# A change to a kernel

A Trainium2 kernel in Tile. Each change is traced through the code before it is run; then its result is given, and at the end why.

## The inputs

From the reference program:

~~~python
kernel_name = 'mk_seq_preln_d1_jaxref_r4_4589a2'
~~~

The reference program's inputs, by name, type and shape:

~~~text
L0_attn_hidden_states: float32 [4, 512, 512]
L0_attn_Wq: float32 [512, 1024]
L0_attn_Wk: float32 [512, 1024]
L0_attn_Wv: float32 [512, 2048]
L0_attn_Wg: float32 [512, 2048]
L0_attn_Ws: float32 [512, 1024]
L0_attn_Wo: float32 [2048, 512]
L0_attn_g_norm_weight: float32 [128]
L0_ffn_gate_w: float32 [512, 1536]
L0_ffn_up_w: float32 [512, 1536]
L0_ffn_down_w: float32 [1536, 512]
L0_ffn_gate_scale: float32 [1536]
L0_ffn_up_scale: float32 [1536]
L0_ffn_down_scale: float32 [512]
~~~

## The kernel

This version passes the check below.

~~~python
from contextlib import ExitStack
import concourse.bass as bass
import concourse.tile as tile
from concourse import mybir
from concourse._compat import with_exitstack
from concourse.masks import make_identity
F32 = mybir.dt.float32
F32R = mybir.dt.float32r
I32 = mybir.dt.int32
AF = mybir.ActivationFunctionType
ALU = mybir.AluOpType
AX = mybir.AxisListType
P = 128
EPS = 1e-5
@with_exitstack
def kernel_body(
    ctx: ExitStack,
    tc: tile.TileContext,
    x: bass.AP,
    Wq: bass.AP,
    Wk: bass.AP,
    Wv: bass.AP,
    Wg: bass.AP,
    Ws: bass.AP,
    Wo: bass.AP,
    g_norm: bass.AP,
    gate_w: bass.AP,
    up_w: bass.AP,
    down_w: bass.AP,
    gate_scale: bass.AP,
    up_scale: bass.AP,
    down_scale: bass.AP,
    out: bass.AP,
):
    nc = tc.nc
    B, T, D = x.shape
    DK = M = 64
    DV = 128
    H = Wq.shape[1] // DK
    FF = gate_w.shape[1]
    NT = T // P
    KC = D // P
    HG = 2
    NG = H // HG
    HM = HG * M
    HV = HG * DV
    TH = T // 2
    NH = NT * HG
    NFC = FF // P
    QSCALE = DK ** -0.5
    const = ctx.enter_context(tc.tile_pool(name="const", bufs=1))
    resid = ctx.enter_context(tc.tile_pool(name="resid", bufs=1))
    xpool = ctx.enter_context(tc.tile_pool(name="xpool", bufs=2))
    one = ctx.enter_context(tc.tile_pool(name="one", bufs=1))
    two = ctx.enter_context(tc.tile_pool(name="two", bufs=2))
    dram = ctx.enter_context(tc.tile_pool(name="dram", bufs=1, space=bass.MemoryType.DRAM))
    ps1 = ctx.enter_context(tc.tile_pool(name="ps1", bufs=1, space=bass.MemoryType.PSUM))
    ps2 = ctx.enter_context(tc.tile_pool(name="ps2", bufs=2, space=bass.MemoryType.PSUM))
    ps3 = ctx.enter_context(tc.tile_pool(name="ps3", bufs=3, space=bass.MemoryType.PSUM))
    turn = [0]
    def bank(name, n=None):
        if n is None:
            n = turn[0]
            turn[0] = (n + 1) % 3
        return ps1.tile([P, 512], F32, tag=f"bank{n}", name=name)
    ident = const.tile([P, P], F32, tag="ident", name="ident")
    make_identity(nc, ident)
    tri = const.tile([P, P], F32, tag="tri", name="tri")
    nc.gpsimd.memset(tri, 1.0)
    nc.gpsimd.affine_select(
        out=tri,
        in_=tri,
        compare_op=ALU.is_ge,
        fill=0.0,
        base=0,
        pattern=[[1, P]],
        channel_multiplier=-1,
    )
    mhalf = const.tile([P, NH], F32, tag="mhalf", name="mhalf")
    nc.gpsimd.memset(mhalf, -0.5)
    dsc = const.tile([P, D], F32, tag="dsc", name="dsc")
    NS = 2 * NFC + 1
    srow = const.tile([NS, P], F32, tag="srow", name="srow")
    scol = const.tile([P, NS], F32, tag="scol", name="scol")
    gwh = const.tile([P, 1], F32, tag="gwh", name="gwh")
    def load_scales():
        nc.gpsimd.dma_start(dsc, down_scale.partition_broadcast(P))
        nc.gpsimd.dma_start(srow[0:NFC, :], gate_scale.rearrange("(c p) -> c p", p=P))
        nc.gpsimd.dma_start(srow[NFC : 2 * NFC, :], up_scale.rearrange("(c p) -> c p", p=P))
        nc.gpsimd.dma_start(srow[2 * NFC : NS, :], g_norm.rearrange("(c p) -> c p", p=P))
    def scale_columns():
        pt = bank("ps_scol")
        nc.tensor.transpose(pt[:, :NS], srow, ident[:NS, :NS])
        nc.vector.tensor_copy(scol, pt[:, :NS])
        nc.vector.tensor_scalar_mul(gwh, scol[:, 2 * NFC : NS], 0.5)
    DELTA = 2.0 ** -12
    UNDER = 1.0 - 2.0 ** -13
    MATRICES = {"s": (Ws, HM), "k": (Wk, HM), "q": (Wq, HM), "v": (Wv, 2 * HV), "g": (Wg, HV)}
    wt = {}
    split = {}
    wo = {}
    work = []
    def other():
        if work:
            work.pop(0)[1]()
    def need(key):
        while any(name == key for name, _ in work):
            other()
    RAW = 1024
    raw, to_fetch = [], []
    for g in range(NG):
        names = [nm for nm in MATRICES if nm != "v" or g % 2 == 1 or g == 0]
        for nm in names:
            n = g if nm != "v" else 0 if g == 0 else (g + 1) // 2
            if nm != "v" or n < NG // 2:
                parts = max(1, KC * MATRICES[nm][1] // RAW)
                to_fetch += [(nm, n, part, KC // parts) for part in range(parts)]
    fetched = [0]
    def fetch():
        if to_fetch:
            nm, g, part, chunks = to_fetch.pop(0)
            src, width = MATRICES[nm]
            tag = f"raw{fetched[0] % 2}"
            fetched[0] += 1
            w = one.tile([P, RAW], F32, tag=tag, name=f"raw_{nm}_{g}_{part}")[:, : chunks * width]
            rows = src[part * chunks * P : (part + 1) * chunks * P, g * width : (g + 1) * width]
            nc.sync.dma_start(
                w.rearrange("p (c n) -> p c n", c=chunks), rows.rearrange("(c p) n -> p c n", p=P)
            )
            raw.append(w)
    def load_matrix(nm, g, first):
        width = MATRICES[nm][1]
        w = one.tile([P, 3, KC * width], F32R, tag=f"w_{nm}", name=f"w_{nm}_{g}")
        wt[nm] = w
        if not first:
            nc.sync.dma_start(w.bitcast(F32), split[nm, g])
            return
        scale = QSCALE if nm == "q" else 1.0
        pieces = KC * width // 512
        def source(n):
            per = min(pieces, RAW // 512)
            return raw[n // per - done[0]][:, n % per * 512 : (n % per + 1) * 512]
        done = [0]
        def high(n):
            nc.scalar.mul(w[:, 0, n * 512 : (n + 1) * 512], source(n), UNDER * scale)
        def rest(n):
            cols = slice(n * 512, (n + 1) * 512)
            hi, lo = w[:, 0, cols].bitcast(F32), w[:, 1, cols].bitcast(F32)
            if scale == 1.0:
                nc.vector.tensor_tensor(w[:, 1, cols], source(n), hi, ALU.subtract)
            else:
                nc.vector.scalar_tensor_tensor(
                    w[:, 1, cols], source(n), scale, hi, ALU.mult, ALU.subtract
                )
            nc.vector.scalar_tensor_tensor(w[:, 2, cols], hi, DELTA, lo, ALU.mult, ALU.subtract)
            if (n + 1) * 512 % RAW == 0 or n + 1 == pieces:
                raw.pop(0)
                done[0] += 1
                fetch()
            if n + 1 == pieces:
                split[nm, g] = dram.tile(
                    [P, 3, KC * width], F32, tag=f"split_{nm}_{g}", name=f"split_{nm}_{g}"
                )
                nc.sync.dma_start(split[nm, g], w.bitcast(F32))
        def step(n):
            if n + 1 < pieces:
                high(n + 1)
            rest(n)
        work.append((nm, lambda: high(0)))
        work.extend((nm, lambda n=n: step(n)) for n in range(pieces))
    def load_wo(g):
        wo[g] = one.tile([P, HG, D], F32, tag="w_o", name=f"w_o_{g}")
        nc.sync.dma_start(wo[g], Wo[g * HV : (g + 1) * HV, :].rearrange("(c p) n -> p c n", p=P))
    x1 = [resid.tile([P, NT, D], F32, tag=f"x1_{b}", name=f"x1_{b}") for b in range(B)]
    xs = {}
    def layernorm(b, which, n_bank=None):
        src = x1[b]
        dst = [
            xpool.tile([P, KC, T], F32R, tag=f"xs{i}", name=f"xs{which}_{b}_{i}")
            for i in range(4 - which)
        ]
        xs[b] = dst
        stats = two.tile([P, NT, 6], F32, tag="stats", name=f"stats{which}_{b}")
        mv = two.tile([P, NT, 2], F32, tag="mv", name=f"mv{which}_{b}")
        rstd = two.tile([P, NT], F32, tag="rstd", name=f"rstd{which}_{b}")
        xn, pts = {}, {}
        def measure(n):
            nc.vector.bn_stats(stats[:, n, :], src[:, n, :])
            nc.vector.bn_aggr(mv[:, n, :], stats[:, n, :])
            nc.vector.tensor_scalar_add(rstd[:, n : n + 1], mv[:, n, 1:2], EPS)
            nc.gpsimd.tensor_tensor(rstd[:, n : n + 1], rstd[:, n : n + 1], mhalf[:, n : n + 1], ALU.pow)
        def normalise(n):
            xn[n] = two.tile([P, D], F32, tag="xn", name=f"xn{which}_{b}_{n}")
            nc.vector.tensor_scalar(
                xn[n], src[:, n, :], mv[:, n, 0:1], rstd[:, n : n + 1], ALU.subtract, ALU.mult
            )
        def transposes(n):
            pt = bank(f"ps_xn{which}_{b}_{n}", n_bank).rearrange("p (c t) -> p c t", c=KC)
            for c in range(KC):
                nc.tensor.transpose(pt[:, c, :], xn[n][:, c * P : (c + 1) * P], ident)
            hi = dst[0][:, :, n * P : (n + 1) * P]
            if which == 1:
                nc.scalar.mul(hi, pt, UNDER)
            else:
                nc.scalar.copy(hi, pt)
            pts[n] = pt
        def parts(n):
            cols = slice(n * P, (n + 1) * P)
            hi, lo = dst[0][:, :, cols].bitcast(F32), dst[1][:, :, cols]
            nc.vector.tensor_tensor(lo, pts[n], hi, ALU.subtract)
            if which == 1:
                nc.vector.scalar_tensor_tensor(
                    dst[2][:, :, cols], lo.bitcast(F32), -1.0 / DELTA, hi, ALU.mult, ALU.add
                )
                nc.scalar.mul(lo, lo.bitcast(F32), 1.0 / DELTA)
        steps = [lambda n=n: measure(n) for n in range(NT)]
        steps.insert(2, lambda: normalise(0))
        steps.insert(4, lambda: normalise(1))
        for n in range(NT):
            steps.append(lambda n=n: transposes(n))
            if n + 2 < NT:
                steps.append(lambda n=n: normalise(n + 2))
            steps.append(lambda n=n: parts(n))
        return steps
    steps = []
    def next_steps(count=1):
        for _ in range(min(count, len(steps))):
            steps.pop(0)()
    QMAX = 464.0
    BIG = 3.0e38
    rounded = [
        dram.tile([P, 3, D], F32, tag=f"rounded_{c}", name=f"rounded_{c}") for c in range(NFC)
    ]
    to_round = [(c, m) for c in range(NFC) for m in range(3)]
    staged = []
    def stage():
        if to_round:
            c, m = to_round.pop(0)
            cols = slice(c * P, (c + 1) * P)
            w = one.tile([P, D], F32, tag="raw0", name=f"qw_{c}_{m}")
            if m < 2:
                src = (gate_w, up_w)[m][:, cols].rearrange("(c p) n -> p c n", p=P)
                nc.sync.dma_start(w.rearrange("p (c n) -> p c n", n=P), src)
            else:
                nc.sync.dma_start(w, down_w[cols, :])
            staged.append((c, m, w))
    def quantize():
        got = {}
        def first():
            c, m, w = got["w"] = staged.pop(0)
            at = one.tile([P, 2, D], F32, tag="raw1", name=f"q_{c}_{m}")
            a, t = got["a"], got["t"] = at[:, 0, :], at[:, 1, :]
            nc.vector.tensor_scalar(t.bitcast(I32), w.bitcast(I32), 0x7FFFFFFF, None, ALU.bitwise_and)
            nc.vector.tensor_scalar(a.bitcast(I32), w.bitcast(I32), 0x7F800000, None, ALU.bitwise_and)
        def second():
            a, t = got["a"], got["t"]
            nc.vector.tensor_scalar(t, t, QMAX, BIG, ALU.is_gt, ALU.mult)
            nc.vector.scalar_tensor_tensor(a, a, 2.0 ** -6, t, ALU.max, ALU.max)
        def third():
            (c, m, w), a, t = got["w"], got["a"], got["t"]
            nc.vector.scalar_tensor_tensor(t, a, 1.5 * 2.0 ** 20, w, ALU.mult, ALU.add)
            nc.vector.scalar_tensor_tensor(w, a, -1.5 * 2.0 ** 20, t, ALU.mult, ALU.add)
            nc.sync.dma_start(rounded[c][:, m, :], w)
            stage()
        return [first, second, third]
    def products(nm, c, col0, low):
        width = MATRICES[nm][1]
        return wt[nm][:, low, c * width + col0 : c * width + col0 + P]
    class Projection:
        def __init__(self, nm, b, col0, name):
            self.nm, self.b, self.col0, self.name = nm, b, col0, name
        def main(self, to):
            self.p = ps3.tile([P, T], F32, tag="proj", name=f"ps_{self.name}")
            for i in range(2):
                for c in range(KC):
                    nc.tensor.matmul(
                        self.p, products(self.nm, c, self.col0, i), xs[self.b][i][:, c, :],
                        start=(i == 0 and c == 0), stop=(i == 1 and c == KC - 1),
                    )
            self.to = to
            nc.scalar.mul(to, self.p, 1.0 + DELTA)
        def mixed(self):
            self.m = ps3.tile([P, T], F32, tag="proj", name=f"ps_{self.name}_m")
            for c in range(KC):
                nc.tensor.matmul(
                    self.m, products(self.nm, c, self.col0, 2), xs[self.b][2][:, c, :],
                    start=(c == 0), stop=(c == KC - 1),
                )
            nc.vector.tensor_tensor(self.to, self.to, self.m, ALU.subtract)
    def project(nm, b, name, to):
        p = Projection(nm, b, 0, name)
        p.main(to)
        p.mixed()
    def project_v(b, n, name, to):
        p = ps3.tile([P, 2 * HV], F32, tag="proj", name=f"ps_{name}")
        m = ps3.tile([P, 2 * HV], F32, tag="proj", name=f"ps_{name}_m")
        for dst, which in ((p, (0, 1)), (m, (2,))):
            for i in which:
                for c in range(KC):
                    nc.tensor.matmul(
                        dst,
                        xs[b][i][:, c, n * P : (n + 1) * P],
                        wt["v"][:, i, c * 2 * HV : (c + 1) * 2 * HV],
                        start=(i == which[0] and c == 0),
                        stop=(i == which[-1] and c == KC - 1),
                    )
            if dst is p:
                nc.scalar.mul(to, p, 1.0 + DELTA)
        nc.vector.tensor_tensor(to, to, m, ALU.subtract)
    def transpose_4(src, name):
        pt = bank(name).rearrange("p (n t) -> p n t", n=NT)
        for n in range(NT):
            s = src[:, n, :] if len(src.shape) == 3 else src[:, n * P : (n + 1) * P]
            nc.tensor.transpose(pt[:, n, :], s, ident)
        return pt
    def diagonal_blocks(lT, rT, name):
        pa = [bank(f"ps_{name}_{h}").rearrange("p (n t) -> p n t", n=NT) for h in range(HG)]
        for n in range(NT):
            cols = slice(n * P, (n + 1) * P)
            for h in range(HG):
                rows = slice(h * M, (h + 1) * M)
                nc.tensor.matmul(pa[h][:, n, :], lT[rows, cols], rT[rows, cols], start=True, stop=True)
        blocks = []
        for h in range(HG):
            a = one.tile([P, NT, P], F32, tag=f"a{h}", name=f"{name}_{h}")
            nc.vector.tensor_tensor(a, pa[h], tri.unsqueeze(1).to_broadcast([P, NT, P]), ALU.mult)
            blocks.append(a)
        return blocks
    def states(left, right, right0, width, name):
        pt = bank(name)[:, : (NT - 1) * width].rearrange("p (n w) -> p n w", w=width)
        for n in range(NT - 1):
            for h in range(HG):
                nc.tensor.matmul(
                    pt[h * M : (h + 1) * M, n, :],
                    left[:, n, h * M : (h + 1) * M],
                    right[:, n, right0 + h * width : right0 + (h + 1) * width],
                    start=True,
                    stop=True,
                )
        return pt
    def add_up(state, pt):
        nc.vector.tensor_copy(state[:, 0, :], pt[:, 0, :])
        for n in range(1, NT - 1):
            nc.vector.tensor_tensor(state[:, n, :], pt[:, n, :], state[:, n - 1, :], ALU.add)
    both_v = {}
    class Heads:
        def __init__(self, g, b):
            self.u, self.g, self.b = f"{g}_{b}", g, b
            self.v0 = g % 2 * HV
        def slots(self):
            self.eT = one.tile([P, T], F32, tag="eT", name=f"eT_{self.u}")
            project("s", self.b, f"s_{self.u}", self.eT)
            nc.vector.tensor_scalar(self.eT, self.eT, 32.0, -32.0, ALU.min, ALU.max)
            nc.scalar.activation(self.eT, self.eT, AF.Exp)
            self.rzT = one.tile([P, T], F32, tag="rzT", name=f"rzT_{self.u}")
        def keys(self):
            self.kT = one.tile([P, T], F32, tag="kT", name=f"kT_{self.u}")
            project("k", self.b, f"k_{self.u}", self.kT)
        def queries(self):
            self.qT = one.tile([P, T], F32, tag="qT", name=f"qT_{self.u}")
            project("q", self.b, f"q_{self.u}", self.qT)
        def values(self, n):
            if n == 0:
                both_v[self.b] = two.tile([P, NT, 2 * HV], F32, tag="v", name=f"v_{self.u}")
            project_v(self.b, n, f"v_{self.u}_{n}", both_v[self.b][:, n, :])
        def running_sum(self, half):
            cols = slice(half * TH, (half + 1) * TH)
            first = 0.0 if half == 0 else self.rzT[:, TH - 1 : TH]
            nc.vector.tensor_tensor_scan(
                self.rzT[:, cols], self.eT[:, cols], self.eT[:, cols], first, ALU.add, ALU.max
            )
        def inverse(self, n):
            cols = slice(n * P, (n + 1) * P)
            nc.vector.reciprocal(self.rzT[:, cols], self.rzT[:, cols])
        def turn_e(self):
            pt = transpose_4(self.eT, f"ps_e_{self.u}")
            self.e = one.tile([P, NT, HM], F32, tag="e", name=f"e_{self.u}")
            nc.scalar.copy(self.e, pt)
        def turn_k(self):
            pt = transpose_4(self.kT, f"ps_kn_{self.u}")
            self.kn = one.tile([P, NT, HM], F32, tag="kn", name=f"kn_{self.u}")
            nc.scalar.copy(self.kn, pt)
        def key_states(self):
            pt = states(self.kn, self.e, 0, M, f"ps_sk_{self.u}")
            self.sk = one.tile([P, NT - 1, M], F32, tag="sk", name=f"sk_{self.u}")
            add_up(self.sk, pt)
        def query_key(self):
            self.a = diagonal_blocks(self.kT, self.qT, f"a_{self.u}")
        def slot_scores(self):
            pok = ps2.tile([P, T], F32, tag="acc", name=f"ps_ok_{self.u}")
            for n in range(1, NT):
                cols = slice(n * P, (n + 1) * P)
                for h in range(HG):
                    rows = slice(h * M, (h + 1) * M)
                    nc.tensor.matmul(
                        pok[rows, cols], self.sk[rows, n - 1, :], self.qT[rows, cols],
                        start=(n == 1), stop=False,
                    )
            for n in range(NT):
                for h in range(HG):
                    rows = slice(h * M, (h + 1) * M)
                    nc.tensor.matmul(
                        pok[rows, n * P : (n + 1) * P],
                        self.e[:, n, rows],
                        self.a[h][:, n, :],
                        start=False,
                        stop=(n == NT - 1),
                    )
            self.okT = one.tile([P, T], F32, tag="kn", name=f"okT_{self.u}")
            nc.vector.tensor_tensor(self.okT, pok, self.rzT, ALU.mult)
        def softmax(self):
            pt = transpose_4(self.okT, f"ps_okn_{self.u}")
            pt = pt.rearrange("p n (h m) -> p (n h) m", m=M)
            mx = two.tile([P, NH], F32, tag="mx", name=f"mx_{self.u}")
            nc.vector.tensor_reduce(mx, pt, AX.X, ALU.max)
            nc.vector.tensor_scalar_mul(mx, mx, -1.0)
            self.ok = one.tile([P, NH, M], F32, tag="ok", name=f"ok_{self.u}")
            self.sm = two.tile([P, NH], F32, tag="sm", name=f"sm_{self.u}")
            for j in range(NH):
                nc.scalar.activation(
                    self.ok[:, j, :], pt[:, j, :], AF.Exp, bias=mx[:, j : j + 1],
                    accum_out=self.sm[:, j : j + 1],
                )
        def value_states(self):
            pt = states(self.e, both_v[self.b], self.v0, DV, f"ps_sv_{self.u}")
            self.sv = one.tile([P, NT - 1, DV], F32, tag="sv", name=f"sv_{self.u}")
            add_up(self.sv, pt)
        def slot_weights(self):
            ok = self.ok.rearrange("p (n h) m -> p n (h m)", h=HG)
            pt = transpose_4(ok, f"ps_w_{self.u}")
            self.wT = one.tile([P, T], F32, tag="kn", name=f"wT_{self.u}")
            nc.vector.tensor_tensor(self.wT, pt.rearrange("p n t -> p (n t)"), self.rzT, ALU.mult)
            nc.vector.scalar_tensor_tensor(self.sm, self.sm, EPS, self.sm, ALU.mult, ALU.mult)
        def weight_slot(self):
            self.bb = diagonal_blocks(self.eT, self.wT, f"b_{self.u}")
        def read_out(self):
            po = [
                ps2.tile([P, NT, DV], F32, tag="acc", name=f"ps_ov_{self.u}_{h}") for h in range(HG)
            ]
            for n in range(1, NT):
                for h in range(HG):
                    rows = slice(h * M, (h + 1) * M)
                    nc.tensor.matmul(
                        po[h][:, n, :],
                        self.wT[rows, n * P : (n + 1) * P],
                        self.sv[rows, n - 1, :],
                        start=(n == 1),
                        stop=False,
                    )
            for h in range(HG):
                for n in range(NT):
                    nc.tensor.matmul(
                        po[h][:, n, :],
                        self.bb[h][:, n, :],
                        both_v[self.b][:, n, self.v0 + h * DV : self.v0 + (h + 1) * DV],
                        start=False,
                        stop=(n == NT - 1),
                    )
            self.og = one.tile([P, HG, NT, DV], F32, tag="og", name=f"og_{self.u}")
            rs = two.tile([P, HG, NT], F32, tag="rs", name=f"rs_{self.u}")
            for h in range(HG):
                for n in range(NT):
                    nc.scalar.activation(
                        self.og[:, h, n, :], po[h][:, n, :], AF.Square, accum_out=rs[:, h, n : n + 1]
                    )
            nc.vector.scalar_tensor_tensor(
                rs, rs, 1.0 / DV, self.sm.rearrange("p (n h) -> p h n", h=HG), ALU.mult, ALU.add
            )
            nc.gpsimd.tensor_tensor(rs, rs, mhalf.rearrange("p (h n) -> p h n", h=HG), ALU.pow)
            for h in range(HG):
                for n in range(NT):
                    nc.scalar.activation(
                        self.og[:, h, n, :], po[h][:, n, :], AF.Copy, scale=rs[:, h, n : n + 1]
                    )
        def gate_main(self, h):
            if h == 0:
                self.sg = one.tile([P, HG, T], F32, tag="sg", name=f"sg_{self.u}")
            self.pg = Projection("g", self.b, h * DV, f"g_{self.u}_{h}")
            self.pg.main(self.sg[:, h, :])
        def gate_mixed(self, h):
            self.pg.mixed()
        def gate_silu(self, h):
            th = one.tile([P, T], F32, tag="th", name=f"th_{self.u}_{h}")
            nc.scalar.activation(th, self.sg[:, h, :], AF.Tanh, scale=0.5)
            nc.vector.scalar_tensor_tensor(
                self.sg[:, h, :], th, 1.0, self.sg[:, h, :], ALU.add, ALU.mult
            )
        def turn_output(self, h):
            if h == 0:
                self.oT = one.tile([P, HG, T], F32, tag="oT", name=f"oT_{self.u}")
            pt = transpose_4(self.og[:, h], f"ps_oT_{self.u}_{h}")
            nc.vector.scalar_tensor_tensor(
                self.oT[:, h, :], pt.rearrange("p n t -> p (n t)"), gwh, self.sg[:, h, :],
                ALU.mult, ALU.mult,
            )
        def project_output(self, n):
            pp = ps3.tile([P, D], F32, tag="proj", name=f"ps_o_{self.u}_{n}")
            for h in range(HG):
                nc.tensor.matmul(
                    pp,
                    self.oT[:, h, n * P : (n + 1) * P],
                    wo[self.g][:, h, :],
                    start=(h == 0),
                    stop=(h == HG - 1),
                )
            to = x1[self.b][:, n, :]
            nc.vector.tensor_tensor(to, to, pp, ALU.add)
    def attention(g, b, before, load):
        X = Heads(g, b)
        even = g % 2 == 0
        def output(n):
            if before:
                before.project_output(n)
        need("s")
        X.slots()
        load("s")
        if before:
            before.turn_output(0)
        other()
        need("k")
        X.keys()
        X.running_sum(0)
        load("k")
        if before:
            before.turn_output(1)
        need("q")
        X.queries()
        X.running_sum(1)
        X.inverse(0)
        load("q")
        X.turn_e()
        X.inverse(1)
        X.turn_k()
        next_steps()
        if even:
            need("v")
            X.values(0)
        else:
            output(0)
        X.inverse(2)
        X.key_states()
        if even:
            X.values(1)
        other()
        X.query_key()
        X.inverse(3)
        next_steps()
        if even:
            X.values(2)
            X.values(3)
            load("v")
        else:
            output(1)
        other()
        X.slot_scores()
        next_steps()
        X.value_states()
        other()
        need("g")
        X.gate_main(0)
        X.softmax()
        X.gate_mixed(0)
        other()
        output(0 if even else 2)
        next_steps()
        X.gate_main(1)
        X.slot_weights()
        X.gate_silu(0)
        X.gate_mixed(1)
        load("g")
        if even:
            output(1)
            other()
            output(2)
        next_steps()
        X.weight_slot()
        other()
        X.gate_silu(1)
        output(3)
        load("o")
        next_steps()
        other()
        X.read_out()
        next_steps(2)
        other()
        other()
        return X
    PLACES = (
        ["w_s", "w_k", "w_q", "w_v", "w_v", "w_v", "w_v", "w_g", "w_g", "xs2", "v", "xs2"]
    )
    SHARED = {"w_v": 4, "w_g": 2}
    fw = {}
    shared = {}
    def load_ffn(c):
        tag = PLACES[c]
        if tag in SHARED:
            if tag not in shared:
                w = one.tile([P, SHARED[tag], 3, D], F32R, tag=tag, name=f"wf_{c}")
                shared[tag] = [w[:, i] for i in range(SHARED[tag])]
            w = shared[tag].pop(0)
        else:
            pool = {"xs2": xpool, "v": two}.get(tag, one)
            w = pool.tile([P, 3, D], F32R, tag=tag, name=f"wf_{c}")
        nc.sync.dma_start(w.bitcast(F32), rounded[c])
        fw[c] = [w[:, i, :] for i in range(3)]
    def project_split(w, b, name):
        pp = ps3.tile([P, T], F32, tag="proj", name=name)
        for c in range(KC):
            for k in range(2):
                nc.tensor.matmul(
                    pp,
                    w[:, c * P : (c + 1) * P],
                    xs[b][k][:, c, :],
                    start=(c == 0 and k == 0),
                    stop=(c == KC - 1 and k == 1),
                )
        return pp
    KEPT = 3
    def ffn_hidden(b, c):
        u = f"{b}_{c}"
        gs = scol[:, c : c + 1]
        us = scol[:, NFC + c : NFC + c + 1]
        pg = project_split(fw[c][0], b, f"ps_fg_{u}")
        act = one.tile([P, T], F32, tag=("th", "kn")[c % 2], name=f"act_{u}")
        nc.scalar.activation(act, pg, AF.Silu, scale=gs)
        pu = project_split(fw[c][1], b, f"ps_fu_{u}")
        h = one.tile([P, T], F32, tag=("a0", "a1")[c % 2], name=f"h_{u}")
        nc.vector.scalar_tensor_tensor(h, pu, us, act, ALU.mult, ALU.mult)
        at = c - NFC + KEPT if b == B - 1 else -1
        tag = ("sg", "og", "oT")[at] if at >= 0 else ("raw0", "raw1")[c % 2]
        both = one.tile([P, 2, T], F32R, tag=tag, name=f"both_{u}")
        hi, lo = both[:, 0, :], both[:, 1, :]
        nc.scalar.copy(hi, h)
        nc.vector.tensor_tensor(lo, h, hi.bitcast(F32), ALU.subtract)
        return hi, lo
    def ffn_down(b, chunks, sums):
        def end(n):
            y = two.tile([P, D], F32, tag="xn", name=f"y_{b}_{n}")
            nc.vector.tensor_tensor(y, sums[n], dsc, ALU.mult)
            nc.vector.tensor_tensor(x1[b][:, n, :], x1[b][:, n, :], y, ALU.add)
            nc.sync.dma_start(out[b, n * P : (n + 1) * P, :], x1[b][:, n, :])
        last = chunks[-1][0] == NFC - 1
        for n in (2, 3, 0, 1):
            for c, parts in chunks:
                for k in range(2):
                    nc.tensor.matmul(
                        sums[n],
                        parts[k][:, n * P : (n + 1) * P],
                        fw[c][2],
                        start=(c == 0 and k == 0),
                        stop=(c == NFC - 1 and k == 1),
                    )
            if last and n > 1:
                end(n)
        if last:
            for n in range(2):
                end(n)
    EVERY = {
        mybir.EngineType.PE,
        mybir.EngineType.DVE,
        mybir.EngineType.Activation,
        mybir.EngineType.Pool,
        mybir.EngineType.SP,
    }
    with tc.manual_schedule(engines=EVERY):
        blocks = x[0].rearrange("(n p) d -> p n d", p=P)
        for n in range(NT):
            (nc.scalar if n % 2 else nc.sync).dma_start(x1[0][:, n, :], blocks[:, n, :])
        fetch()
        fetch()
        for nm in MATRICES:
            load_matrix(nm, 0, True)
        load_wo(0)
        first = layernorm(0, 1)
        for i, step in enumerate(first):
            step()
            if i == 6:
                other()
        for b in range(1, B):
            nc.sync.dma_start(x1[b], x[b].rearrange("(n p) d -> p n d", p=P))
        load_scales()
        units = [(g, b) for b0 in range(0, B, 2) for g in range(NG) for b in (b0, b0 + 1)]
        before = None
        to_come = [3 * NFC]
        for i, (g, b) in enumerate(units):
            last = i + 1 == len(units)
            def load(nm):
                after = (i + 1 + 2 * (nm == "v")) // 2 * 2
                if nm == "o":
                    if b % 2 == 0 and i > 0:
                        load_wo(g)
                elif b % 2 == 1 and after < len(units):
                    n = units[after][0]
                    load_matrix(nm, n // 2 if nm == "v" else n, after < len(units) // 2)
            if i == 0 or (g, b) == (0, 2):
                steps += layernorm(b + 1, 1)
            elif (g, b) == (NG - 1, 1):
                steps += layernorm(2, 1)
            elif last:
                steps += layernorm(0, 2)
            if (g, b) == (0, 2):
                assert not to_fetch and not raw
                stage()
            if b > 1:
                for _ in range(min(2 if g == 0 else 3 if g % 2 else 2, to_come[0])):
                    work += [("round", f) for f in quantize()]
                    to_come[0] -= 1
            before = attention(g, b, before, load)
            next_steps(len(steps))
            if i == 0:
                scale_columns()
        while work:
            other()
        assert not to_round and not staged
        for c in range(NFC):
            load_ffn(c)
        prev, kept = None, []
        for b in range(B):
            for c in range(NFC):
                h = ffn_hidden(b, c)
                if b == 0 and 0 < c < 3:
                    before.turn_output(c - 1)
                if b == 0 and 2 < c < 3 + NT:
                    before.project_output(c - 3)
                if c == 1 and b + 1 < B:
                    steps += layernorm(b + 1, 2, 2)
                if prev is not None:
                    pb, pc, parts = prev
                    if pc == 0:
                        sums = [
                            ps2.tile([P, D], F32, tag="acc", name=f"ps_fd_{pb}_{n}") for n in range(2)
                        ]
                        sums += [bank(f"ps_fe_{pb}_{n}", n) for n in range(2)]
                    if pb == B - 1 and pc >= NFC - KEPT:
                        kept.append((pc, parts))
                    else:
                        ffn_down(pb, [(pc, parts)], sums)
                if c > 1:
                    next_steps(2)
                prev = (b, c, h)
        ffn_down(B - 1, kept + [(c, h)], sums)
_INS = [
    "L0_attn_hidden_states",
    "L0_attn_Wq",
    "L0_attn_Wk",
    "L0_attn_Wv",
    "L0_attn_Wg",
    "L0_attn_Ws",
    "L0_attn_Wo",
    "L0_attn_g_norm_weight",
    "L0_ffn_gate_w",
    "L0_ffn_up_w",
    "L0_ffn_down_w",
    "L0_ffn_gate_scale",
    "L0_ffn_up_scale",
    "L0_ffn_down_scale",
]
_OUTS = [((4, 512, 512), "float32")]
def kernel(**inputs):
    import numpy as _np
    import concourse.bacc as _bacc
    import concourse.tile as _tile
    from concourse import mybir as _mybir
    from concourse.bass_utils import run_bass_kernel_spmd as _run
    nc = _bacc.Bacc("TRN2", target_bir_lowering=False, num_devices=1)
    arrays, args = {}, []
    for name in _INS:
        a = _np.ascontiguousarray(inputs[name])
        arrays[f"in_{name}_dram"] = a
        args.append(nc.dram_tensor(f"in_{name}_dram", a.shape, _mybir.dt.from_np(a.dtype), kind="ExternalInput").ap())
    for i, (shape, dtype) in enumerate(_OUTS):
        dt = _mybir.dt.from_np(_np.dtype(dtype))
        args.append(nc.dram_tensor(f"out_{i}_dram", shape, dt, kind="ExternalOutput").ap())
    with _tile.TileContext(nc) as tc:
        kernel_body(tc, *args)
    r = _run(nc, [arrays], core_ids=[0])
    got = tuple(r.results[0][f"out_{i}_dram"] for i in range(len(_OUTS)))
    return got[0]
~~~

## The check

Each version is built for the chip and then run in the instruction-level simulator with its race detector on. The run must end, and the outputs must be finite and agree with the reference within bounds. A version can fail by a data race, a semaphore race, a deadlock, NaN or inf, wrong values, a read of memory that it has not written, or a refusal by the build. The simulator fills memory that was never written with NaN and refuses most reads of bytes that still belong to an earlier tile. Tile gives a tile its slot at its first write; tiles of one tag take their slots in the order in which the code first writes them, while other ready work may be reordered; a deadlock over slots is found when the kernel is built.

## Change 1, to the kernel above

~~~diff
--- before.py
+++ after.py
@@ -58,10 +58,19 @@
     ps2 = ctx.enter_context(tc.tile_pool(name="ps2", bufs=2, space=bass.MemoryType.PSUM))
     ps3 = ctx.enter_context(tc.tile_pool(name="ps3", bufs=3, space=bass.MemoryType.PSUM))
     turn = [0]
+    held = {}
+    def once(step):
+        left = [step]
+        def run():
+            if left:
+                left.pop()()
+        return run
     def bank(name, n=None):
         if n is None:
             n = turn[0]
             turn[0] = (n + 1) % 3
+        if n in held:
+            held.pop(n)()
         return ps1.tile([P, 512], F32, tag=f"bank{n}", name=name)
     ident = const.tile([P, P], F32, tag="ident", name="ident")
     make_identity(nc, ident)
@@ -78,11 +87,15 @@
     )
     mhalf = const.tile([P, NH], F32, tag="mhalf", name="mhalf")
     nc.gpsimd.memset(mhalf, -0.5)
+    QMAX = 464.0
+    limits = const.tile([P, 2], F32, tag="limits", name="limits")
+    nc.gpsimd.memset(limits[:, 0:1], -QMAX)
+    nc.gpsimd.memset(limits[:, 1:2], 2.0 ** -6)
     dsc = const.tile([P, D], F32, tag="dsc", name="dsc")
     NS = 2 * NFC + 1
     srow = const.tile([NS, P], F32, tag="srow", name="srow")
     scol = const.tile([P, NS], F32, tag="scol", name="scol")
-    gwh = const.tile([P, 1], F32, tag="gwh", name="gwh")
+    gw = scol[:, 2 * NFC : NS]
     def load_scales():
         nc.gpsimd.dma_start(dsc, down_scale.partition_broadcast(P))
         nc.gpsimd.dma_start(srow[0:NFC, :], gate_scale.rearrange("(c p) -> c p", p=P))
@@ -92,7 +105,6 @@
         pt = bank("ps_scol")
         nc.tensor.transpose(pt[:, :NS], srow, ident[:NS, :NS])
         nc.vector.tensor_copy(scol, pt[:, :NS])
-        nc.vector.tensor_scalar_mul(gwh, scol[:, 2 * NFC : NS], 0.5)
     DELTA = 2.0 ** -12
     UNDER = 1.0 - 2.0 ** -13
     MATRICES = {"s": (Ws, HM), "k": (Wk, HM), "q": (Wq, HM), "v": (Wv, 2 * HV), "g": (Wg, HV)}
@@ -171,6 +183,10 @@
     def load_wo(g):
         wo[g] = one.tile([P, HG, D], F32, tag="w_o", name=f"w_o_{g}")
         nc.sync.dma_start(wo[g], Wo[g * HV : (g + 1) * HV, :].rearrange("(c p) n -> p c n", p=P))
+    steps = []
+    def next_step():
+        if steps:
+            steps.pop(0)()
     x1 = [resid.tile([P, NT, D], F32, tag=f"x1_{b}", name=f"x1_{b}") for b in range(B)]
     xs = {}
     def layernorm(b, which, n_bank=None):
@@ -213,20 +229,35 @@
                     dst[2][:, :, cols], lo.bitcast(F32), -1.0 / DELTA, hi, ALU.mult, ALU.add
                 )
                 nc.scalar.mul(lo, lo.bitcast(F32), 1.0 / DELTA)
-        steps = [lambda n=n: measure(n) for n in range(NT)]
-        steps.insert(2, lambda: normalise(0))
-        steps.insert(4, lambda: normalise(1))
-        for n in range(NT):
-            steps.append(lambda n=n: transposes(n))
+        if (b, which) == (0, 1):
+            for n in range(NT):
+                measure(n)
+                if n > 0:
+                    normalise(n - 1)
+                    transposes(n - 1)
+                if n > 1:
+                    parts(n - 2)
+                if n == 1:
+                    other()
+            normalise(NT - 1)
+            transposes(NT - 1)
+            parts(NT - 2)
+            parts(NT - 1)
+            return
+        key = f"xn{which}_{b}_"
+        todo = [(key + "m", lambda n=n: measure(n)) for n in range(NT)]
+        todo.insert(2, (key + "0", lambda: normalise(0)))
+        todo.insert(4, (key + "1", lambda: normalise(1)))
+        work[:0] = todo
+        def step(n):
+            need(key + str(n))
+            transposes(n)
+            run = once(lambda: parts(n))
+            held[(turn[0] - 1) % 3 if n_bank is None else n_bank] = run
+            work.insert(0, (f"xs_{b}", run))
             if n + 2 < NT:
-                steps.append(lambda n=n: normalise(n + 2))
-            steps.append(lambda n=n: parts(n))
-        return steps
-    steps = []
-    def next_steps(count=1):
-        for _ in range(min(count, len(steps))):
-            steps.pop(0)()
-    QMAX = 464.0
+                work.insert(1, (key + str(n + 2), lambda: normalise(n + 2)))
+        steps.extend(lambda n=n: step(n) for n in range(NT))
     BIG = 3.0e38
     rounded = [
         dram.tile([P, 3, D], F32, tag=f"rounded_{c}", name=f"rounded_{c}") for c in range(NFC)
@@ -237,7 +268,8 @@
         if to_round:
             c, m = to_round.pop(0)
             cols = slice(c * P, (c + 1) * P)
-            w = one.tile([P, D], F32, tag="raw0", name=f"qw_{c}_{m}")
+            tag = "qw" if (3 * c + m) % 2 else "raw0"
+            w = one.tile([P, D], F32, tag=tag, name=f"qw_{c}_{m}")
             if m < 2:
                 src = (gate_w, up_w)[m][:, cols].rearrange("(c p) n -> p c n", p=P)
                 nc.sync.dma_start(w.rearrange("p (c n) -> p c n", n=P), src)
@@ -250,12 +282,13 @@
             c, m, w = got["w"] = staged.pop(0)
             at = one.tile([P, 2, D], F32, tag="raw1", name=f"q_{c}_{m}")
             a, t = got["a"], got["t"] = at[:, 0, :], at[:, 1, :]
-            nc.vector.tensor_scalar(t.bitcast(I32), w.bitcast(I32), 0x7FFFFFFF, None, ALU.bitwise_and)
+            nc.scalar.activation(t, w, AF.Abs)
+            nc.scalar.activation(t, t, AF.Relu, bias=limits[:, 0:1])
+            nc.scalar.activation(t, t, AF.Identity, bias=limits[:, 1:2], scale=BIG)
+        def second():
+            (c, m, w), a, t = got["w"], got["a"], got["t"]
             nc.vector.tensor_scalar(a.bitcast(I32), w.bitcast(I32), 0x7F800000, None, ALU.bitwise_and)
-        def second():
-            a, t = got["a"], got["t"]
-            nc.vector.tensor_scalar(t, t, QMAX, BIG, ALU.is_gt, ALU.mult)
-            nc.vector.scalar_tensor_tensor(a, a, 2.0 ** -6, t, ALU.max, ALU.max)
+            nc.vector.tensor_tensor(a, a, t, ALU.max)
         def third():
             (c, m, w), a, t = got["w"], got["a"], got["t"]
             nc.vector.scalar_tensor_tensor(t, a, 1.5 * 2.0 ** 20, w, ALU.mult, ALU.add)
@@ -287,9 +320,11 @@
                     start=(c == 0), stop=(c == KC - 1),
                 )
             nc.vector.tensor_tensor(self.to, self.to, self.m, ALU.subtract)
-    def project(nm, b, name, to):
+    def project(nm, b, name, to, between=None):
         p = Projection(nm, b, 0, name)
         p.main(to)
+        if between:
+            between()
         p.mixed()
     def project_v(b, n, name, to):
         p = ps3.tile([P, 2 * HV], F32, tag="proj", name=f"ps_{name}")
@@ -353,25 +388,24 @@
             nc.vector.tensor_scalar(self.eT, self.eT, 32.0, -32.0, ALU.min, ALU.max)
             nc.scalar.activation(self.eT, self.eT, AF.Exp)
             self.rzT = one.tile([P, T], F32, tag="rzT", name=f"rzT_{self.u}")
-        def keys(self):
+        def keys(self, between):
             self.kT = one.tile([P, T], F32, tag="kT", name=f"kT_{self.u}")
-            project("k", self.b, f"k_{self.u}", self.kT)
-        def queries(self):
+            project("k", self.b, f"k_{self.u}", self.kT, between)
+        def queries(self, between):
             self.qT = one.tile([P, T], F32, tag="qT", name=f"qT_{self.u}")
-            project("q", self.b, f"q_{self.u}", self.qT)
+            project("q", self.b, f"q_{self.u}", self.qT, between)
         def values(self, n):
             if n == 0:
                 both_v[self.b] = two.tile([P, NT, 2 * HV], F32, tag="v", name=f"v_{self.u}")
             project_v(self.b, n, f"v_{self.u}_{n}", both_v[self.b][:, n, :])
-        def running_sum(self, half):
-            cols = slice(half * TH, (half + 1) * TH)
-            first = 0.0 if half == 0 else self.rzT[:, TH - 1 : TH]
-            nc.vector.tensor_tensor_scan(
-                self.rzT[:, cols], self.eT[:, cols], self.eT[:, cols], first, ALU.add, ALU.max
-            )
-        def inverse(self, n):
-            cols = slice(n * P, (n + 1) * P)
-            nc.vector.reciprocal(self.rzT[:, cols], self.rzT[:, cols])
+        def running_sum(self):
+            self.z = one.tile([P, T], F32, tag="kn", name=f"z_{self.u}")
+            nc.vector.tensor_tensor_scan(self.z, self.eT, self.eT, 0.0, ALU.add, ALU.max)
+            nc.scalar.activation(self.rzT, self.z, AF.Ln)
+            nc.scalar.activation(self.rzT, self.rzT, AF.Exp, scale=-1.0)
+        def inverse(self):
+            nc.vector.scalar_tensor_tensor(self.z, self.z, -1.0, self.rzT, ALU.mult, ALU.mult)
+            nc.vector.scalar_tensor_tensor(self.rzT, self.z, 2.0, self.rzT, ALU.add, ALU.mult)
         def turn_e(self):
             pt = transpose_4(self.eT, f"ps_e_{self.u}")
             self.e = one.tile([P, NT, HM], F32, tag="e", name=f"e_{self.u}")
@@ -413,14 +447,15 @@
             pt = pt.rearrange("p n (h m) -> p (n h) m", m=M)
             mx = two.tile([P, NH], F32, tag="mx", name=f"mx_{self.u}")
             nc.vector.tensor_reduce(mx, pt, AX.X, ALU.max)
-            nc.vector.tensor_scalar_mul(mx, mx, -1.0)
             self.ok = one.tile([P, NH, M], F32, tag="ok", name=f"ok_{self.u}")
+            nc.vector.tensor_tensor(
+                self.ok, pt, mx.unsqueeze(2).to_broadcast([P, NH, M]), ALU.subtract
+            )
+            nc.scalar.activation(self.ok, self.ok, AF.Exp)
             self.sm = two.tile([P, NH], F32, tag="sm", name=f"sm_{self.u}")
-            for j in range(NH):
-                nc.scalar.activation(
-                    self.ok[:, j, :], pt[:, j, :], AF.Exp, bias=mx[:, j : j + 1],
-                    accum_out=self.sm[:, j : j + 1],
-                )
+        def softmax_sum(self):
+            nc.vector.tensor_reduce(self.sm, self.ok, AX.X, ALU.add)
+            nc.vector.scalar_tensor_tensor(self.sm, self.sm, EPS, self.sm, ALU.mult, ALU.mult)
         def value_states(self):
             pt = states(self.e, both_v[self.b], self.v0, DV, f"ps_sv_{self.u}")
             self.sv = one.tile([P, NT - 1, DV], F32, tag="sv", name=f"sv_{self.u}")
@@ -430,7 +465,6 @@
             pt = transpose_4(ok, f"ps_w_{self.u}")
             self.wT = one.tile([P, T], F32, tag="kn", name=f"wT_{self.u}")
             nc.vector.tensor_tensor(self.wT, pt.rearrange("p n t -> p (n t)"), self.rzT, ALU.mult)
-            nc.vector.scalar_tensor_tensor(self.sm, self.sm, EPS, self.sm, ALU.mult, ALU.mult)
         def weight_slot(self):
             self.bb = diagonal_blocks(self.eT, self.wT, f"b_{self.u}")
         def read_out(self):
@@ -459,19 +493,21 @@
             self.og = one.tile([P, HG, NT, DV], F32, tag="og", name=f"og_{self.u}")
             rs = two.tile([P, HG, NT], F32, tag="rs", name=f"rs_{self.u}")
             for h in range(HG):
-                for n in range(NT):
-                    nc.scalar.activation(
-                        self.og[:, h, n, :], po[h][:, n, :], AF.Square, accum_out=rs[:, h, n : n + 1]
-                    )
+                nc.scalar.activation(self.og[:, h], po[h], AF.Square)
+                nc.vector.tensor_reduce(rs[:, h, :], self.og[:, h], AX.X, ALU.add)
             nc.vector.scalar_tensor_tensor(
                 rs, rs, 1.0 / DV, self.sm.rearrange("p (n h) -> p h n", h=HG), ALU.mult, ALU.add
             )
             nc.gpsimd.tensor_tensor(rs, rs, mhalf.rearrange("p (h n) -> p h n", h=HG), ALU.pow)
-            for h in range(HG):
-                for n in range(NT):
-                    nc.scalar.activation(
-                        self.og[:, h, n, :], po[h][:, n, :], AF.Copy, scale=rs[:, h, n : n + 1]
-                    )
+            self.po, self.rs = po, rs
+        def scale_output(self):
+            nc.vector.tensor_tensor(
+                self.og[:, 0], self.po[0], self.rs[:, 0].unsqueeze(2).to_broadcast([P, NT, DV]), ALU.mult
+            )
+            for n in range(NT):
+                nc.scalar.activation(
+                    self.og[:, 1, n, :], self.po[1][:, n, :], AF.Copy, scale=self.rs[:, 1, n : n + 1]
+                )
         def gate_main(self, h):
             if h == 0:
                 self.sg = one.tile([P, HG, T], F32, tag="sg", name=f"sg_{self.u}")
@@ -481,16 +517,18 @@
             self.pg.mixed()
         def gate_silu(self, h):
             th = one.tile([P, T], F32, tag="th", name=f"th_{self.u}_{h}")
-            nc.scalar.activation(th, self.sg[:, h, :], AF.Tanh, scale=0.5)
-            nc.vector.scalar_tensor_tensor(
-                self.sg[:, h, :], th, 1.0, self.sg[:, h, :], ALU.add, ALU.mult
-            )
+            nc.scalar.activation(th, self.sg[:, h, :], AF.Exp, scale=-1.0)
+            nc.scalar.activation(th, th, AF.Ln, bias=1.0)
+            nc.scalar.activation(th, th, AF.Exp, scale=-1.0)
+            return th
+        def gate_mult(self, h, th):
+            nc.vector.tensor_tensor(self.sg[:, h, :], self.sg[:, h, :], th, ALU.mult)
         def turn_output(self, h):
             if h == 0:
                 self.oT = one.tile([P, HG, T], F32, tag="oT", name=f"oT_{self.u}")
             pt = transpose_4(self.og[:, h], f"ps_oT_{self.u}_{h}")
             nc.vector.scalar_tensor_tensor(
-                self.oT[:, h, :], pt.rearrange("p n t -> p (n t)"), gwh, self.sg[:, h, :],
+                self.oT[:, h, :], pt.rearrange("p n t -> p (n t)"), gw, self.sg[:, h, :],
                 ALU.mult, ALU.mult,
             )
         def project_output(self, n):
@@ -511,49 +549,53 @@
         def output(n):
             if before:
                 before.project_output(n)
+        need(f"xs_{b}")
         need("s")
         X.slots()
         load("s")
         if before:
-            before.turn_output(0)
+            before.scale_output()
         other()
         need("k")
-        X.keys()
-        X.running_sum(0)
+        X.keys(X.running_sum)
         load("k")
-        if before:
-            before.turn_output(1)
+        other()
         need("q")
-        X.queries()
-        X.running_sum(1)
-        X.inverse(0)
+        X.queries(X.inverse)
         load("q")
         X.turn_e()
-        X.inverse(1)
-        X.turn_k()
-        next_steps()
         if even:
+            X.turn_k()
             need("v")
             X.values(0)
-        else:
-            output(0)
-        X.inverse(2)
-        X.key_states()
-        if even:
+            if before:
+                before.turn_output(0)
+            X.key_states()
             X.values(1)
-        other()
-        X.query_key()
-        X.inverse(3)
-        next_steps()
-        if even:
+            other()
+            if before:
+                before.turn_output(1)
+            X.query_key()
             X.values(2)
+            other()
+            next_step()
             X.values(3)
             load("v")
         else:
+            if before:
+                before.turn_output(0)
+            X.turn_k()
+            if before:
+                before.turn_output(1)
+            X.key_states()
+            X.query_key()
+            output(0)
+            other()
+            next_step()
             output(1)
         other()
         X.slot_scores()
-        next_steps()
+        next_step()
         X.value_states()
         other()
         need("g")
@@ -561,27 +603,28 @@
         X.softmax()
         X.gate_mixed(0)
         other()
+        th = X.gate_silu(0)
         output(0 if even else 2)
-        next_steps()
+        next_step()
         X.gate_main(1)
+        X.gate_mult(0, th)
         X.slot_weights()
-        X.gate_silu(0)
+        X.softmax_sum()
         X.gate_mixed(1)
         load("g")
+        th = X.gate_silu(1)
         if even:
             output(1)
             other()
             output(2)
-        next_steps()
+        next_step()
         X.weight_slot()
-        other()
-        X.gate_silu(1)
+        X.gate_mult(1, th)
         output(3)
         load("o")
-        next_steps()
         other()
+        next_step()
         X.read_out()
-        next_steps(2)
         other()
         other()
         return X
@@ -671,11 +714,7 @@
         for nm in MATRICES:
             load_matrix(nm, 0, True)
         load_wo(0)
-        first = layernorm(0, 1)
-        for i, step in enumerate(first):
-            step()
-            if i == 6:
-                other()
+        layernorm(0, 1)
         for b in range(1, B):
             nc.sync.dma_start(x1[b], x[b].rearrange("(n p) d -> p n d", p=P))
         load_scales()
@@ -693,20 +732,21 @@
                     n = units[after][0]
                     load_matrix(nm, n // 2 if nm == "v" else n, after < len(units) // 2)
             if i == 0 or (g, b) == (0, 2):
-                steps += layernorm(b + 1, 1)
+                layernorm(b + 1, 1)
             elif (g, b) == (NG - 1, 1):
-                steps += layernorm(2, 1)
+                layernorm(2, 1)
             elif last:
-                steps += layernorm(0, 2)
+                layernorm(0, 2)
             if (g, b) == (0, 2):
                 assert not to_fetch and not raw
                 stage()
             if b > 1:
-                for _ in range(min(2 if g == 0 else 3 if g % 2 else 2, to_come[0])):
+                for _ in range(min(0 if units[i] == (0, 2) else 3 if g % 2 else 2, to_come[0])):
                     work += [("round", f) for f in quantize()]
                     to_come[0] -= 1
             before = attention(g, b, before, load)
-            next_steps(len(steps))
+            while steps:
+                next_step()
             if i == 0:
                 scale_columns()
         while work:
@@ -714,16 +754,20 @@
         assert not to_round and not staged
         for c in range(NFC):
             load_ffn(c)
+        assert not work and not steps
         prev, kept = None, []
         for b in range(B):
+            need(f"xs_{b}")
             for c in range(NFC):
                 h = ffn_hidden(b, c)
+                if b == 0 and c == 0:
+                    before.scale_output()
                 if b == 0 and 0 < c < 3:
                     before.turn_output(c - 1)
                 if b == 0 and 2 < c < 3 + NT:
                     before.project_output(c - 3)
                 if c == 1 and b + 1 < B:
-                    steps += layernorm(b + 1, 2, 2)
+                    layernorm(b + 1, 2, 2)
                 if prev is not None:
                     pb, pc, parts = prev
                     if pc == 0:
@@ -736,7 +780,10 @@
                     else:
                         ffn_down(pb, [(pc, parts)], sums)
                 if c > 1:
-                    next_steps(2)
+                    for _ in range(2):
+                        other()
+                    if c > 5:
+                        next_step()
                 prev = (b, c, h)
         ffn_down(B - 1, kept + [(c, h)], sums)
 _INS = [
~~~

### Trace

1. The hunks in order.
 - `held`, `once`, `bank()`: a deferred step runs before its PSUM bank tag is taken again.
 - `limits` [128,2] is new. `gwh` goes; `gw` is a slice of `scol`.
 - `layernorm` no longer returns steps. It puts measure/normalise entries at the front of `work`, four `step(n)` into `steps`, and `parts(n)` into `work` and `held`.
 - `stage`/`quantize`: new tag `qw`; ScalarE builds the clamp.
 - `project(..., between)`; `running_sum` uses a new `z` in tag `kn`, with Ln/Exp and a Newton step.
 - `softmax` subtracts on VectorE; `softmax_sum` is separate.
 - `read_out` squares whole heads; `scale_output` is deferred to the next unit.
 - `gate_silu` uses Exp/Ln/Exp in `th`, then `gate_mult`.
 - `attention`, the main loop and the FFN loop reorder `other()` and `next_step()`.

2. `bank`/`held`. Could a parked PSUM tile block its successor? `transposes(n)` takes one bank and advances `turn[0]`, so `(turn[0] - 1) % 3` names that bank, and `held.pop(n)()` emits `parts` before the next tile of the tag. If `work` ran it earlier, `left` is empty and the call does nothing. For the FFN `n_bank` is 2. Closed.

3. SBUF space with T=D=512. x1 32 KiB and xs 48 KiB give 81920 B. raw 8, s/k/q 18, v 24, g 12 and o 4 KiB give 67584. Taking eT, rzT, kT, qT, e, kn, sk, a0, a1, ok, sv, og, sg, th and oT gives 35072. `qw` adds 2048; xn and v add 20480. Constants come to about 3720 and small tiles to about 500. The total is about 211300 of about 208 KiB: `qw` fits, though tightly.

4. `quantize`. t = 3e38·relu(|w|−464) + 2^-6, and a = max(exponent bits, t). Below 464 the relu is 0 and t = 2^-6, which matches the old floor. Above 464 the old version also multiplied 3e38 by 1.5·2^20, so both overflow. `limits` is written by two memsets before any use, and the bias operands are [128,1]. Values agree.

5. `z` in tag `kn`. First write: the scan, inside `keys`. The earlier owner, `wT` of the last unit, is last read in its `read_out`, which is emitted earlier. Last use of `z`: `inverse`, inside `queries`, before `turn_k` writes `kn`. The Newton step is r(2 − zr), which is right. z lies between e^-32 and 512·e^32, so Ln is finite and approximation errors shrink quadratically. Closed.

6. `scale_output` with `acc` (2 slots). `po[0]`, `po[1]` stay live until after the next `X.slots()`; the next `acc` tile is `pok` in `slot_scores`, later. For the last unit, `scale_output` comes at FFN c=0 and `sums` at c=1. One PSUM input per VectorE instruction, as the Trainium skill's PSUM page requires. `gate_mult(0, th)` precedes the second `th`, and x·exp(−ln(1+e^−x)) is silu, so the missing 0.5 matches `gw` in place of `gwh`. `softmax_sum` reads `ok` before the next unit's `ok`, and `sm` is finished before `read_out`. Nothing breaks.

7. The `work` order in `layernorm`. Starting from m0,m1,m2,m3, `todo.insert(2, ...)` and `todo.insert(4, ...)` give [m0, m1, n0, m2, n1, m3]. `step(n)` inserts `parts(n)` at 0 and `normalise(n + 2)` at 1. Does every `normalise(k)` still come after `measure(k)`? That needs m2 to be popped before `step(0)` and m3 before `step(1)`.

8. First trip, i=0. `need("s")` finds `s` entries behind the six layernorm entries, so all six run before any step. Then step 0 leaves p0,n2 in front, and the order is right here.

9. Middle trip, unit (NG−1, 1), where `layernorm(2, 1)` is queued. The projection entries were drained by the needs of (NG−1, 0). Loads toward the next half have `after < len(units) // 2` false, so `load_matrix` only issues a DMA and queues nothing. `need("xs_1")`, `need("s")`, `need("k")` and `need("q")` therefore pop nothing. NG is 8, so g is odd and the else branch is taken.
 - `other()` after `scale_output`: m0.
 - `other()` after `load("k")`: m1.
 - `other()` after `output(0)`: n0.
 - `next_step()`: `need("xn1_2_0")` finds none; the inserts make `work` = [p0, n2, m2, n1, m3].

10. Continuing: `output(1)`, then `other()` pops p0. After `slot_scores`, `next_step()` runs `step(1)`; `need("xn1_2_1")` pops n2 first, then m2, then n1. So `normalise(2)` is emitted before `measure(2)`. It reads `mv[:, n, 0:1]` and `rstd[:, n : n + 1]` with n=2. The only writers of those columns are `bn_aggr(mv[:, n, :], ...)`, `tensor_scalar_add(rstd[...])` and the pow in `measure(2)`, all still to come. Dependencies are traced in code order, so a later write cannot satisfy this read, and the manual schedule does not move it.

11. What lies in those bytes? `mv` and `rstd` come from `two` with 2 slots. `mv1_0` and `mv1_1` took the two slots; `mv1_2` is the third tile and reuses one. Its columns 0 and 1 were written by m0 and m1, while column 2 holds only an earlier tile's bytes. The check refuses such a read.

12. Unit (0,2), `layernorm(3, 1)`, even branch: four `other()` calls precede the first step, so m2 is done and `work` = [p0, n2, n1, m3]. The next `other()` pops p0; `step(1)` pops n2 and n1, and its inserts give [p1, n3, m3], so n3 precedes m3: the same fault. The last unit repeats step 9's order, since its inserted entries also stand in front of the rounding work.

13. Forecast. The arithmetic, tag order and space questions close. Step 10 is fixed by the emission order on every schedule: `normalise(2)` of batch 2 reads statistics not yet written for its tile, in a reused slot. The simulator should refuse that read before any value is compared.

Verdict before the run: it reads memory that it has not written, or goes out of bounds (chance of passing: 4 in 100).

### Result

The version read memory that it had not written, or went out of bounds.

~~~text
RuntimeError: Attempt to read data for sbuf tensor mv1_2_5055 (id: 493) accessed memory that's potentially conflicting with
  - mv1_0_134 (line 200, id: 29)
~~~

## Trying a fix

Step 10 found this. The message's mv1_2_5055 is the statistics tile from layernorm(2, 1), read by normalise(2) before measure(2) wrote its column, while those bytes still counted as mv1_0_134, the tile that held the reused slot. Step 12's batch 3 and last-unit cases share the line.

~~~diff
--- before.py
+++ after.py
@@ -251,4 +251,5 @@
         work[:0] = todo
         def step(n):
+            need(key + "m")
             need(key + str(n))
             transposes(n)
~~~

Every step now drains all four measurements before it queues normalise(n + 2), which covers batches 2 and 3 and the last unit. Only normalise(0) and normalise(1) precede the first transposes, so two xn slots suffice, and no space is added. The other queued entries stand behind. Bank turns keep their count. What remains is a fault in the second half that the early stop hid, in the rounding through qw or in the values. Chance of passing: 87 in 100.

The patched version passed the check.

The run confirms that draining the measurements removes the refused read and that no second fault shows in the simulator; the patched version was not run on a chip. The patch cures the fault. It gives up some interleaving: `step(0)` now also drains `measure(3)`, which only `normalise(3)`, queued by `step(1)`, needs. It sits in the shared `step`, so no other place is left to mend.

## Why change 1 failed

The rule, from the code and the message: a read needs its write earlier in emission order, and the queue keeps that order only if no consumer is inserted ahead of its own waiting producer. An entry that does not depend on the waiting ones, such as `parts(0)` here, may go in front of them. The earlier kernel's list held all four `measure` calls before the first `transposes`, with each `normalise(n + 2)` appended later.

On hardware the output would be wrong too (inferred, not run): by the code, `normalise(2)` would use stale statistics from another batch.

The trace in hindsight. Step 10 decided it, with steps 7 and 9 supplying the queue order and step 11 the reuse of a two-slot tag.

One false detail in step 9: "The projection entries were drained by the needs of (NG−1, 0)". Unit (NG−2, 1) queues nine `s`, `k`, `q` and `g` entries, and its own eleven `other()` calls already pop them; no `v` entry is left by then. `work` is still empty when `layernorm(2, 1)` is queued, so the order that step 9 derives stands.

Step 12's order n3 before m3 at unit (0,2) also follows from the code; the added line removes it too. The patched version's pass settles the `kn`, `acc` and arithmetic doubts of steps 4 to 6 for the simulator only.

To carry over. When a fixed list of steps becomes a queue with front insertions, run the queue through each caller's pop sequence and check that every consumer still follows its producer, above all where a caller pops fewer entries before the first insertion.
